# A change to a kernel

A Trainium2 kernel in Tile. Each change is traced through the code before it is run; then its result is given, and at the end why.

## The inputs

From the reference program:

~~~python
kernel_name = 'mk_prb_d1_jaxref_r4_f2f730'
~~~

The reference program's inputs, by name, type and shape:

~~~text
L0_attn_x: float32 [16, 512, 256]
L0_attn_Wq: float32 [256, 256]
L0_attn_Wk: float32 [256, 256]
L0_attn_Wv: float32 [256, 256]
L0_attn_Wo: float32 [256, 256]
L0_ffn_router_w: float32 [32, 256]
L0_ffn_router_bias: float32 [32]
L0_ffn_gate_w: float32 [32, 128, 256]
L0_ffn_up_w: float32 [32, 128, 256]
L0_ffn_down_w: float32 [32, 256, 128]
L0_ffn_sgate_w: float32 [512, 256]
L0_ffn_sup_w: float32 [512, 256]
L0_ffn_sdown_w: float32 [256, 512]
~~~

## The kernel

This version passes the check below. Parts that the changes do not touch are left out, as marked.

~~~python
from contextlib import ExitStack
import numpy as np
import concourse.bass as bass
import concourse.tile as tile
from concourse import mybir
from concourse._compat import with_exitstack
from concourse.ap import dram_disjoint_views
from concourse.masks import make_identity
F32 = mybir.dt.float32
BF16 = mybir.dt.bfloat16
I32 = mybir.dt.int32
U32 = mybir.dt.uint32
AF = mybir.ActivationFunctionType
ALU = mybir.AluOpType
AX = mybir.AxisListType
PSUM = bass.MemoryType.PSUM
DRAM = bass.MemoryType.DRAM
P = 128
B, S, D = 16, 512, 256
NT = S // P
T = B * NT
NH, DH, HP = 16, 16, 32
NC = NH * HP // P
E, H, TOPK = 32, 128, 4
HS = H * TOPK
BLK = 256
BC = BLK // P
NBLK = (B * S * TOPK + E * (BLK - 1)) // BLK
KMAX = B * S // BLK
NVIEWS = 8
EPS = 1e-5
MASKED = -1e30
LOWEST = -3e38
ROPE_BASE = 10000.0
LAG = 10
ROUNDS = B * 2 * 10
# ... lines 37 to 55 stand in the diff
    ps_k = ctx.enter_context(tc.tile_pool(name="ps_k", bufs=1, space=PSUM))
    ps_o = ctx.enter_context(tc.tile_pool(name="ps_o", bufs=1, space=PSUM))
    psum = ctx.enter_context(tc.tile_pool(name="psum", bufs=3, space=PSUM))
# ... lines 59 to 65 stand in the diff
    nc.gpsimd.memset(causal, 0.0)
    nc.gpsimd.affine_select(
        out=causal[:, S - P :], in_=causal[:, S - P :], compare_op=ALU.is_ge, fill=MASKED, base=0,
        pattern=[[-1, P]], channel_multiplier=1,
    )
    junk = const.tile([P, S], BF16, tag="junk", name="junk")
    tri = const.tile([P, P], BF16, tag="tri", name="tri")
    ones = const.tile([P, P], BF16, tag="ones", name="ones")
    nc.gpsimd.memset(ones, 1.0)
    nc.gpsimd.affine_select(
        out=tri, in_=ones, compare_op=ALU.is_gt, fill=0.0, base=0,
        pattern=[[1, P]], channel_multiplier=-1,
    )
    rw_sb = const.tile([P, 2, E], F32, tag="rw", name="rw_sb")
    rb_sb = const.tile([P, E], F32, tag="rb", name="rb_sb")
    nc.scalar.dma_start(rw_sb, rw.rearrange("(c p) e -> p c e", p=P))
    nc.scalar.dma_start(rb_sb, rb.partition_broadcast(P))
    sg_sb = const.tile([P, 2, HS], F32, tag="sg", name="sg_sb")
    su_sb = const.tile([P, 2, HS], F32, tag="su", name="su_sb")
    sd_sb = const.tile([P, HS // P, D], F32, tag="sd", name="sd_sb")
    nc.scalar.dma_start(sg_sb, sg.rearrange("(c p) h -> p c h", p=P))
    nc.scalar.dma_start(su_sb, su.rearrange("(c p) h -> p c h", p=P))
    nc.scalar.dma_start(sd_sb, sd.rearrange("(c p) d -> p c d", p=P))
    wqkv_sb = const.tile([P, 2, 3 * D], F32, tag="wqkv", name="wqkv_sb")
    wo_sb = const.tile([P, 2, D], F32, tag="wo", name="wo_sb")
    rope_sb = const.tile([P, NT, 2, DH // 2], F32, tag="rope", name="rope_sb")
    nc.scalar.dma_start(wqkv_sb, wqkv.rearrange("(c p) e -> p c e", p=P))
# ... lines 93 to 100 stand in the diff
    def sum_so_far(b, i2):
        while (b, i2) in open_sums:
            hooks["go_on"]((b, i2))
        open_sums.add((b, i2))
        return acc_d[b, i2] if added.get((b, i2)) else x_v[b][:, 2 * i2 : 2 * i2 + 2, :]
    def store_sum(b, i2, tile):
        stores[b, i2] = tile
    def issue_store(b, i2):
        n = added[b, i2] = added.get((b, i2), 0) + 1
        open_sums.discard((b, i2))
        nc.sync.dma_start(
            acc_d[b, i2] if n < 3 else out_v[b][:, 2 * i2 : 2 * i2 + 2, :], stores.pop((b, i2))
        )
    def issue_stores():
        for key in list(stores):
            issue_store(*key)
    def shared_steps(pool, b, i2, xt=None, xr=None):
        name = f"{b}_{i2}"
        hold = {"xt": xt, "xr": xr}
        def load():
            hold["xt"] = pool.tile([P, 2, 2 * P], F32, tag="sxt", name=f"sxt_{name}", bufs=3)
            nc.sync.dma_start(hold["xt"], xt_d[b][:, :, 2 * i2 * P : 2 * (i2 + 1) * P])
        def gate_up(m):
            if m == 2 and hold["xr"] is None:
                hold["xr"] = pool.tile([P, 2, D], F32, tag="sxr", name=f"sxr_{name}", bufs=3)
                nc.sync.dma_start(hold["xr"], sum_so_far(b, i2))
            if m == 0:
                hold["h"] = pool.tile([P, HS // P, 2 * P], F32, tag="hs", name=f"hs_{name}", bufs=2)
            ps = bank([P, 2, 2 * P], f"psgu_{name}_{m}")
            for u, w in ((0, sg_sb), (1, su_sb)):
                for c in range(2):
                    nc.tensor.matmul(
                        ps[:, u, :], lhsT=w[:, c, m * P : (m + 1) * P], rhs=hold["xt"][:, c, :],
                        start=(c == 0), stop=(c == 1),
                    )
            glu(pool, hold["h"][:, m, :], ps, f"s{name}_{m}")
        def down():
            hold["py"] = bank([P, 2, D], f"psd_{name}")
            down_half(0)
        def down_half(il):
            for m in range(HS // P):
                nc.tensor.matmul(
                    hold["py"][:, il, :], lhsT=hold["h"][:, m, il * P : (il + 1) * P],
                    rhs=sd_sb[:, m, :], start=(m == 0), stop=(m == HS // P - 1),
                )
            if il == 1:
                nc.vector.tensor_tensor(hold["xr"], hold["xr"], hold["py"], ALU.add)
                store_sum(b, i2, hold["xr"])
        return (
            load,
# ... lines 151 to 153 left out
    def glu(pool, dst, ps, name):
        th = pool.tile([P, 2 * P], F32, tag="th", name=f"th_{name}", bufs=3)
        nc.scalar.activation(th, ps[:, 0, :], AF.Tanh, scale=0.5)
        gs = pool.tile([P, 2 * P], F32, tag="gs", name=f"gs_{name}", bufs=3)
        nc.vector.scalar_tensor_tensor(gs, th, 1.0, ps[:, 0, :], ALU.add, ALU.mult)
        nc.vector.scalar_tensor_tensor(dst, gs, 0.5, ps[:, 1, :], ALU.mult, ALU.mult)
    def interleaved_shared(pool, halves):
        made = [shared_steps(pool, *half) for half in halves]
        out = []
        for n in range(len(made) + 1):
            dn = made[n - 1][2] if n else []
            gu = made[n][1] if n < len(made) else []
            if gu:
# ... lines 167 to 171 left out
                out.append((1.7, begin))
                out.append((1.7, gu[1]))
            if dn:
                out.append((1.7, dn[0]))
            if gu:
                out.append((1.7, gu[2]))
            if dn:
                out.append((1.7, dn[1]))
            if gu:
                out.append((1.7, gu[3]))
        return out
    early = ctx.enter_context(ExitStack())
    epool = early.enter_context(tc.tile_pool(name="early", bufs=2, side="right"))
    fixed = ctx.enter_context(tc.tile_pool(name="afix", bufs=1))
    qk = [fixed.tile([P, 2 * NH, HP], F32, tag=f"qk{i}", name=f"qk{i}") for i in range(2)]
    va = [
        [fixed.tile([P, NH, HP], F32, tag=f"va{s}{i}", name=f"va{s}{i}") for i in range(NT)]
        for s in range(2)
    ]
    top = [
        [fixed.tile([P, P], F32, tag=f"top{c}{i}", name=f"top{c}{i}") for i in range(NT)]
        for c in range(2)
    ]
    def constant_parts():
        for i in range(2):
            nc.gpsimd.memset(qk[i], 0.0)
            nc.gpsimd.memset(qk[i][:, NH:, DH : DH + 1], -1.0)
        for s in range(2):
            for i in range(NT):
                nc.gpsimd.memset(va[s][i], 0.0)
                nc.gpsimd.memset(va[s][i][:, :, DH : DH + 1], 1.0)
        for c in range(2):
            for i in range(NT):
                nc.gpsimd.memset(top[c][i], 0.0)
# ... lines 206 to 212 stand in the diff
        nc.gpsimd.memset(cum[0], 0.0)
        power = big.tile([P, NT], F32, tag="power", name="power")
        nc.gpsimd.memset(power, -0.5)
        iota_e = big.tile([P, E], F32, tag="iota_e", name="iota_e")
        nc.gpsimd.iota(
# ... lines 218 to 236 stand in the diff
            mv = work.tile([P, NT, 2], F32, tag="mv", name=f"mv_{b}")
            for i in range(NT):
                nc.vector.bn_stats(bn[:, i, :], xin[b][:, i, :])
                nc.vector.bn_aggr(mv[:, i, :], bn[:, i, :])
# ... lines 241 to 253 stand in the diff
            pt = pool.tile([P, 2, S], F32, tag=tag, name=f"ptx_{b}")
            for c in range(2):
                for i in range(NT):
                    nc.tensor.transpose(
                        pt[:, c, i * P : (i + 1) * P], xn[:, i, c * P : (c + 1) * P], ident
                    )
            xts[b] = work.tile([P, 2, S], F32, tag="xt", name=f"xt_{b}")
            nc.scalar.copy(xts[b], pt)
# ... lines 262 to 283 stand in the diff
                idxf.unsqueeze(3).to_broadcast([P, NT, TOPK, E]),
# ... lines 285 to 290 stand in the diff
            nc.gpsimd.tensor_tensor(ch, two[:, :, 0, :], two[:, :, 1, :], ALU.add)
            bf = before[b] = work.tile([P, NT, E], BF16, tag="before", name=f"before_{b}")
            nc.gpsimd.tensor_copy(bf[:, 0, :], cum[b % 2])
            for i in range(NT):
                nc.gpsimd.tensor_tensor(
                    bf[:, i + 1, :] if i + 1 < NT else cum[(b + 1) % 2],
                    bf[:, i, :], ch[:, i, :], ALU.add,
                )
        def rank(b):
            ts = slice(b * NT, (b + 1) * NT)
            pr = bank([P, NT, E], f"pr_{b}")
            nc.tensor.matmul(pr, lhsT=tri, rhs=chosen[b], start=True, stop=False)
            nc.tensor.matmul(pr, lhsT=ones, rhs=before[b], start=False, stop=True)
            picked = work.tile([P, NT, TOPK, E], F32, tag="picked", name=f"picked_{b}", bufs=2)
            nc.vector.tensor_tensor(
# ... lines 306 to 317 stand in the diff
            if it == B:
                constant_parts()
            gu, dn = [], []
            if 2 <= it < B + 2:
                b = it - 2
                steps[b] = shared_steps(epool, b, 0, xts[b][:, :, : 2 * P], xin[b][:, 0:2, :])
# ... lines 324 to 344 stand in the diff
                gu[3]()
        issue_stores()
        halves = [(b, 1) for b in range(B)]
        n1 = EARLY_SHARED - B
        fill = interleaved_shared(epool, halves[:n1])
        def fill_in(n):
            for _, step in fill[:n]:
                step()
            del fill[:n]
        pc = bank([P, E], "pc")
        nc.tensor.matmul(pc, lhsT=ones, rhs=cum[B % 2], start=True, stop=True)
        total = big.tile([P, E], F32, tag="total", name="total")
        nc.vector.tensor_copy(total, pc)
        iota_k = big.tile([P, KMAX], F32, tag="iota_k", name="iota_k")
        nc.gpsimd.iota(
            iota_k, pattern=[[BLK, KMAX]], base=0, channel_multiplier=0,
            allow_small_or_imprecise_dtypes=True,
        )
        over = big.tile([P, E, KMAX], F32, tag="over", name="over")
        nc.vector.tensor_tensor(
            over,
            total.unsqueeze(2).to_broadcast([P, E, KMAX]),
            iota_k.unsqueeze(1).to_broadcast([P, E, KMAX]),
            ALU.is_gt,
        )
        nblk = big.tile([P, E], F32, tag="nblk", name="nblk")
        nc.vector.tensor_reduce(nblk, over, AX.X, ALU.add)
        ends = [const.tile([P, E], F32, tag=f"ends{k}", name=f"ends{k}") for k in range(2)]
        nc.vector.tensor_copy(ends[0], nblk)
        end, nxt = ends
        step = 1
        while step < E:
            nc.vector.tensor_copy(nxt[:, :step], end[:, :step])
            nc.vector.tensor_tensor(nxt[:, step:], end[:, step:], end[:, : E - step], ALU.add)
            end, nxt = nxt, end
            step *= 2
        first = big.tile([P, E], BF16, tag="first", name="first")
        nc.vector.tensor_tensor(first, end, nblk, ALU.subtract)
        q = T // 4
# ... lines 384 to 390 stand in the diff
            )
            fb = work.tile([P, q * TOPK], F32, tag="fb", name=f"fb{k}", bufs=2)
            nc.vector.tensor_reduce(fb, fp, AX.X, ALU.add)
            nc.vector.scalar_tensor_tensor(
                fb, fb, float(BLK), posr[:, ts, :].rearrange("p t j -> p (t j)"),
# ... lines 396 to 412 stand in the diff
            iota_b, pattern=[[1, NBLK]], base=0, channel_multiplier=0,
            allow_small_or_imprecise_dtypes=True,
        )
        iota_p = epool.tile([P, 1], F32, tag="iota_p", name="iota_p", bufs=1)
        nc.gpsimd.iota(
# ... lines 418 to 424 stand in the diff
            past = epool.tile([P, third, E], F32, tag="past", name=f"past{k}", bufs=1)
            nc.vector.tensor_tensor(
                past,
                end.unsqueeze(1).to_broadcast([P, third, E]),
                iota_b[:, bs].unsqueeze(2).to_broadcast([P, third, E]),
                ALU.is_le,
# ... lines 431 to 453 stand in the diff
                        pt[:, dc, c * P : (c + 1) * P], rows[:, c, dc * P : (dc + 1) * P], ident
                    )
            xt[n] = pool.tile([P, 2, BLK], F32, tag="xbt", name=f"xbt_{n}", bufs=3)
            nc.scalar.copy(xt[n], pt)
        def gate_up(n):
            pg = bank([P, 2, BLK], f"pg_{n}")
            rows = xt.pop(n)
            for u in range(2):
                for dc in range(2):
                    at = (2 * u + dc) * H
                    nc.tensor.matmul(
                        pg[:, u, :], lhsT=w[n][:, at : at + H], rhs=rows[:, dc, :],
                        start=(dc == 0), stop=(dc == 1),
# ... lines 467 to 472 stand in the diff
            for c in range(BC):
                nc.tensor.matmul(
                    py[:, c, :], lhsT=h[:, c * P : (c + 1) * P], rhs=w[n][:, 2 * D :],
                    start=True, stop=True,
# ... lines 477 to 494 stand in the diff
            if 0 <= n - 1 < NBLK:
# ... lines 496 to 539 stand in the diff
                kts[b] = work.tile([P, NC, S], F32, tag="kt", name=f"kt_{b}")
                qts[b] = work.tile([P, NC, S], F32, tag="qt", name=f"qt_{b}")
            tok = slice(i * P, (i + 1) * P)
            pqk = bank([P, 2 * D], f"pqk_{b}_{i}")
            for c in range(2):
                nc.tensor.matmul(
                    pqk, lhsT=xts[b][:, c, tok], rhs=wqkv_sb[:, c, : 2 * D],
                    start=(c == 0), stop=(c == 1),
                )
            half = DH // 2
            pq3 = pqk.rearrange("p (a e) -> p a e", e=half)
            tcos = work.tile([P, 4 * NH, half], F32, tag="tcos", name=f"tcos_{b}_{i}", bufs=1)
            tsin = work.tile([P, 4 * NH, half], F32, tag="tsin", name=f"tsin_{b}_{i}", bufs=1)
            for dst, s in ((tcos, 0), (tsin, 1)):
                nc.vector.tensor_tensor(
                    dst, pq3,
                    rope_sb[:, i, s, :].unsqueeze(1).to_broadcast([P, 4 * NH, half]),
                    ALU.mult,
# ... lines 558 to 560 left out
            nc.vector.tensor_tensor(
                qk[i % 2][:, :, :half], c4[:, :, 0, :], s4[:, :, 1, :], ALU.subtract
            )
            nc.vector.tensor_tensor(
                qk[i % 2][:, :, half:DH], c4[:, :, 1, :], s4[:, :, 0, :], ALU.add
            )
        def project_v(b, i):
            tok = slice(i * P, (i + 1) * P)
            pv = bank([P, D], f"pv_{b}_{i}")
            for c in range(2):
                nc.tensor.matmul(
                    pv, lhsT=xts[b][:, c, tok], rhs=wqkv_sb[:, c, 2 * D :],
                    start=(c == 0), stop=(c == 1),
                )
            nc.scalar.copy(va[b % 2][i][:, :, :DH], pv.rearrange("p (h e) -> p h e", e=DH))
        def turn(b, i, dst, h0):
            tok = slice(i * P, (i + 1) * P)
            pt = bank([P, NC, P], f"pt_{b}_{i}_{h0}")
            for c in range(NC):
                nc.tensor.transpose(
                    pt[:, c, :],
                    qk[i % 2][:, h0 + 4 * c : h0 + 4 * c + 4, :].rearrange("p h e -> p (h e)"),
                    ident,
                )
            nc.scalar.copy(dst[b][:, :, tok], pt)
        def scores(r):
            jobs = []
            if r < ROUNDS:
                b, s = divmod(r, 20)
                p, s = divmod(s, 10)
                g0 = 0 if s % 2 == 0 else 2
                sq = ps_q.tile([P, 2, S], F32, tag="q", name=f"sq_{r}")
                jobs.append([
# ... lines 594 to 598 left out
            if r >= LAG:
                bk, sk = divmod(r - LAG, 20)
                pk, sk = divmod(sk, 10)
                k0 = 2 if sk % 2 == 0 else 0
                st = ps_k.tile([P, 2, S], F32, tag="k", name=f"sk_{r}")
                jobs.append([
                    (st[:, h, col : col + S - k * P],
# ... lines 606 to 614 left out
            if r < ROUNDS:
                for c, i, col in BLOCKS_Q[s // 2]:
                    n = (i + 1) * P
                    for h in range(2):
                        at = (g0 + h) * HP + DH
# ... lines 620 to 631 left out
        def cut():
            for pe, j in uncut:
                for _, _, col in BLOCKS_K[j]:
                    diag = pe[:, :, col : col + P]
                    nc.gpsimd.affine_select(
                        out=diag, in_=diag, compare_op=ALU.is_ge, fill=0.0, base=0,
                        pattern=[[0, 2], [1, P]], channel_multiplier=-1,
                    )
            uncut.clear()
        def maxima(b, p, c):
# ... lines 642 to 645 left out
            nc.vector.tensor_tensor(dst, dst, pt, ALU.add)
        pos_o = {}
        def values(b, p, c):
            po = ps_o.tile([P, S], F32, tag="o", name=f"po_{b}_{p}_{c}")
            for k in range(NT):
                j, col = PLACE_K[c, k]
                for g in range(4):
                    nc.tensor.matmul(
                        po[g * HP : (g + 1) * HP, k * P :],
                        lhsT=va[b % 2][k][:, 8 * p + 4 * c + g, :],
                        rhs=pes[b, p, j, g // 2][:, g % 2, col : col + S - k * P],
                        start=(k == 0), stop=(k == NT - 1), skip_group_check=True,
                    )
            oc = work.tile([P, S], F32, tag="oc", name=f"oc_{b}_{p}_{c}")
            nc.scalar.copy(oc, po)
            pos_o[b, p, c] = oc
        def normalized(b, p, c):
            oc = pos_o.pop((b, p, c))
            if c == 0:
                ots[b, p] = work.tile([P, NT, P], F32, tag="ot", name=f"ot_{b}_{p}")
            pt = bank([P, NT, P], f"pot_{b}_{p}_{c}")
            for i in range(NT):
                nc.tensor.transpose(pt[:, i, :], oc[:, i * P : (i + 1) * P], ident)
            p4 = pt.rearrange("p i (g e) -> p i g e", e=HP)
            rs = work.tile([P, NT, 4], F32, tag="rs", name=f"rs_{b}_{p}_{c}")
            nc.vector.reciprocal(rs, p4[:, :, :, DH])
            nc.vector.tensor_tensor(
# ... lines 673 to 676 left out
                rs.unsqueeze(3).to_broadcast([P, NT, 4, DH]),
                ALU.mult,
            )
        def turned(b, p):
            ot = ots.pop((b, p))
            pt = bank([P, S], f"pto_{b}_{p}")
            for i in range(NT):
                nc.tensor.transpose(pt[:, i * P : (i + 1) * P], ot[:, i, :], ident)
            oTs[b, p] = work.tile([P, S], F32, tag="oT", name=f"oT_{b}_{p}", bufs=3)
            nc.scalar.copy(oTs[b, p], pt)
        def before_finish(b, i2):
            xrs[b, i2] = work.tile([P, 2, D], F32, tag="xr", name=f"xr_{b}_{i2}")
            nc.sync.dma_start(xrs[b, i2], sum_so_far(b, i2))
        def finish(b, i2):
            xr = xrs.pop((b, i2))
            pa = bank([P, 2, D], f"pa_{b}_{i2}")
            for il in range(2):
                i = 2 * i2 + il
                for c in range(2):
                    nc.tensor.matmul(
                        pa[:, il, :], lhsT=oTs[b, c][:, i * P : (i + 1) * P], rhs=wo_sb[:, c, :],
                        start=(c == 0), stop=(c == 1),
                    )
            nc.vector.tensor_tensor(xr, xr, pa, ALU.add)
            store_sum(b, i2, xr)
        events = {}
        def at(r, cost, step):
            events.setdefault(r, []).append((cost, step))
        for b in range(B):
            for p in range(2):
                r = 20 * b + 10 * p
                at(r + 7, 0.45, lambda b=b, p=p: maxima(b, p, 0))
                at(r + 11, 0.45, lambda b=b, p=p: maxima(b, p, 1))
                for c, rv in ((0, r + LAG + 6), (1, r + LAG + 10)):
                    at(rv, 2.3, lambda b=b, p=p, c=c: values(b, p, c))
                    at(rv + 1, 0.45, lambda b=b, p=p, c=c: normalized(b, p, c))
                at(r + LAG + 12, 0.45, lambda b=b, p=p: turned(b, p))
            for i2 in range(2):
                at(20 * b + LAG + 21 + i2, 0.0, lambda b=b, i2=i2: before_finish(b, i2))
                at(20 * b + LAG + 23 + i2, 1.75, lambda b=b, i2=i2: finish(b, i2))
            if b + 1 < B:
                at(20 * b + 7, 0.0, lambda b=b: fetch(b + 1))
                for i in range(NT):
                    r = 20 * b + LAG + 1 + 2 * i
                    at(r, 1.75, lambda b=b, i=i: project(b + 1, i))
                    at(r, 0.9, lambda b=b, i=i: project_v(b + 1, i))
# ... lines 723 to 733 stand in the diff
            for j in range(TOPK):
                t = b * NT + i
                nc.gpsimd.indirect_dma_start(
                    out=views[(t * TOPK + j) % NVIEWS],
                    out_offset=bass.IndirectOffsetOnAxis(ap=pos[:, t, j : j + 1], axis=0),
                    in_=rows[b][:, i, :],
                    in_offset=None,
                )
        rows = {}
        for b in range(B):
            at(max(0, SCATTER_EVERY * (b - 1)), 0.0, lambda b=b: scatter(b, 0))
            for i in range(NT):
                at(SCATTER_EVERY * b + i * SCATTER_EVERY // NT, 0.0, lambda b=b, i=i: scatter(b, i + 1))
        fetch(0)
        done = 0
        for i in range(NT):
            project(0, i)
            project_v(0, i)
            for cost, step in fill[:2]:
                step()
# ... lines 754 to 771 stand in the diff
        hooks["go_on"] = go_on
        def begin(stage):
            for _, step in state["fill"]:
                step()
            issue_stores()
            (early if stage == 1 else state["pool"]).close()
            state["pool"] = ExitStack()
            pool = state["pool"].enter_context(
                tc.tile_pool(name=f"fill{stage}", bufs=2, side="right")
            )
            if stage == 1:
                state["fill"] = expert_steps(pool)
            else:
                state["fill"] = interleaved_shared(pool, halves[n1:])
                state["combine"] = combine_steps(pool)
            state["stage"] = stage
        last = ROUNDS + LAG + 16
        busy = [sum(c for c, _ in events.get(r, [])) + 1.3 * (r < ROUNDS + LAG) for r in range(last)]
        bounds = {0: 0, R_MOE: 1, R_LAST: 2}
        ends = {0: R_MOE, 1: R_LAST, 2: ROUNDS + 6}
        for r in range(last):
            if r in bounds:
# ... lines 794 to 796 left out
                level = (sum(c for c, _ in state["fill"]) + sum(busy[r:until])) / (until - r)
                owed = 0.0
            cut()
            if r < ROUNDS + LAG:
                scores(r)
            issue_stores()
            owed = owed + level - busy[r] if r < ROUNDS + 6 else 1e9
            todo = list(events.get(r, []))
            while state["fill"] and owed > state["fill"][0][0] / 2:
                cost, step = state["fill"].pop(0)
                step()
                owed -= cost
                if todo:
                    todo.pop(0)[1]()
# ... lines 811 to 820 stand in the diff
    import concourse.bacc as bacc
    from concourse.bass_utils import run_bass_kernel_spmd
    given = {k: np.asarray(v) for k, v in inputs.items()}
    def heads_first(name):
        return given[name].transpose(0, 2, 1).reshape(E, 2, P, H).transpose(0, 2, 1, 3).reshape(E, P, D)
    inv = (1.0 / ROPE_BASE ** (np.arange(0, DH, 2, dtype=np.float32) / DH)).astype(np.float32)
    angle = np.outer(np.arange(S, dtype=np.float32), inv)
    arrays = {
        "x": given["L0_attn_x"],
        "wqkv": np.concatenate([given[f"L0_attn_W{c}"].T for c in "qkv"], axis=1),
        "wo": given["L0_attn_Wo"].T,
        "rope": np.stack([np.cos(angle), np.sin(angle)], axis=1).astype(np.float32),
        "rw": given["L0_ffn_router_w"].T,
        "rb": given["L0_ffn_router_bias"],
        "wexp": np.concatenate(
# ... lines 836 to 840 left out
            axis=2,
        ).reshape(E * P, 3 * D),
        "sg": given["L0_ffn_sgate_w"].T,
        "su": given["L0_ffn_sup_w"].T,
        "sd": given["L0_ffn_sdown_w"].T,
# ... lines 846 to 852 left out
    out = nc.dram_tensor("out", (B, S, D), F32, kind="ExternalOutput").ap()
# ... lines 854 to 856 left out
~~~

## The check

Each version is built for the chip and then run in the instruction-level simulator with its race detector on. The run must end, and the outputs must be finite and agree with the reference within bounds. A version can fail by a data race, a semaphore race, a deadlock, NaN or inf, wrong values, a read of memory that it has not written, or a refusal by the build. The simulator fills memory that was never written with NaN and refuses most reads of bytes that still belong to an earlier tile. Tile gives a tile its slot at its first write; tiles of one tag take their slots in the order in which the code first writes them, while other ready work may be reordered; a deadlock over slots is found when the kernel is built.

## Change 1, to the kernel above

~~~diff
--- before.py
+++ after.py
@@ -37,19 +37,20 @@
 BLOCKS_Q = [[(0, 3, 0)], [(0, 2, 0), (0, 0, 384)], [(0, 1, 0), (1, 1, 256)], [(1, 3, 0)], [(1, 2, 0), (1, 0, 384)]]
 BLOCKS_K = [[(0, 0, 0)], [(0, 1, 0), (0, 3, 384)], [(0, 2, 0), (1, 2, 256)], [(1, 0, 0)], [(1, 1, 0), (1, 3, 384)]]
 PLACE_K = {(c, k): (j, col) for j, blocks in enumerate(BLOCKS_K) for c, k, col in blocks}
-SCATTER_EVERY = 6
-R_MOE = 98
-R_LAST = 240
-EARLY_SHARED = 24
+SCATTER_EVERY = 7
+R_MOE = 114
+R_LAST = 298
+EARLY_SHARED = 28
+W_AT, E_AT, ID_AT, ROW = D, D + TOPK, D + 2 * TOPK, 272
 @with_exitstack
 def block_kernel(ctx: ExitStack, tc, x, wqkv, wo, rope, rw, rb, wexp, sg, su, sd, out):
     nc = tc.nc
     ctx.enter_context(tc.manual_schedule())
     const = ctx.enter_context(tc.tile_pool(name="const", bufs=1))
     dram = ctx.enter_context(tc.tile_pool(name="dram", bufs=1, space=DRAM))
-    xs = dram.tile([NBLK * BLK, D], F32, tag="xs", name="xs")
-    ys = dram.tile([NBLK * BLK, D], F32, tag="ys", name="ys")
-    xn_d = dram.tile([B, P, NT, D], F32, tag="xn_d", name="xn_d")
+    xs = dram.tile([NBLK * BLK, ROW], F32, tag="xs", name="xs")
+    moe = [dram.tile([B * S + P, D], F32, tag=f"moe{c}", name=f"moe{c}") for c in range(BC)]
+    xn_d = dram.tile([B, P, NT, ROW], F32, tag="xn_d", name="xn_d")
     xt_d = dram.tile([B, P, 2, S], F32, tag="xt_d", name="xt_d")
     acc_d = dram.tile([B, 2, P, 2, D], F32, tag="acc_d", name="acc_d")
     ps_q = ctx.enter_context(tc.tile_pool(name="ps_q", bufs=1, space=PSUM))
@@ -59,7 +60,7 @@
     x_v = x.rearrange("b (i p) d -> b p i d", p=P)
     out_v = out.rearrange("b (i p) d -> b p i d", p=P)
     xs_v = xs.rearrange("(n p c) d -> n p c d", p=P, c=BC)
-    ys_v = ys.rearrange("(n p c) d -> n p c d", p=P, c=BC)
+    moe_v = [m[: B * S, :].rearrange("(b i p) d -> b p i d", b=B, p=P) for m in moe]
     ident = const.tile([P, P], F32, tag="ident", name="ident")
     make_identity(nc, ident)
     causal = const.tile([P, S], BF16, tag="causal", name="causal")
@@ -93,8 +94,8 @@
     nc.scalar.dma_start(wo_sb, wo.rearrange("(c p) e -> p c e", p=P))
     nc.scalar.dma_start(rope_sb, rope.rearrange("(i p) s e -> p i s e", p=P))
     pos = const.tile([P, T, TOPK], I32, tag="pos", name="pos")
-    wtop = const.tile([P, T, TOPK], F32, tag="wtop", name="wtop")
     widx = const.tile([P, NBLK], I32, tag="widx", name="widx")
+    bexp = const.tile([P, NBLK], F32, tag="bexp", name="bexp")
     def bank(shape, name):
         return psum.tile(shape, F32, tag="m", name=name)
     added, open_sums, hooks, stores = {}, set(), {}, {}
@@ -206,7 +207,6 @@
     with ExitStack() as phase:
         big = phase.enter_context(tc.tile_pool(name="route", bufs=1))
         work = phase.enter_context(tc.tile_pool(name="lnwork", bufs=3))
-        top8 = big.tile([P, T, 8], F32, tag="top8", name="top8")
         hot = big.tile([P, T, TOPK, E], BF16, tag="hot", name="hot")
         posr = big.tile([P, T, TOPK], F32, tag="posr", name="posr")
         cum = [big.tile([P, E], BF16, tag=f"cum{k}", name=f"cum{k}") for k in range(2)]
@@ -218,19 +218,25 @@
             iota_e, pattern=[[1, E]], base=0, channel_multiplier=0,
             allow_small_or_imprecise_dtypes=True,
         )
-        zero = big.tile([P, 8 * D], F32, tag="zero", name="zero")
-        nc.vector.memset(zero, 0.0)
-        zeros = list(range(0, NBLK, 4))
+        ids = big.tile([P, T + 1], I32, tag="ids", name="ids")
+        nc.gpsimd.iota(ids, pattern=[[P, T + 1]], base=0, channel_multiplier=1)
+        empty = big.tile([P, 2, BC, ROW], F32, tag="empty", name="empty")
+        nc.vector.memset(empty, 0.0)
+        nc.gpsimd.tensor_copy(
+            empty[:, :, :, ID_AT].bitcast(I32),
+            ids[:, T : T + 1].unsqueeze(2).to_broadcast([P, 2, BC]),
+        )
+        zeros = list(range(0, NBLK, 2))
         xin, xts, chosen, before = {}, {}, {}, {}
         def load(b):
-            xin[b] = work.tile([P, NT, D], F32, tag="xin", name=f"xin_{b}", bufs=8)
+            xin[b] = work.tile([P, NT, D], F32, tag="xin", name=f"xin_{b}", bufs=6)
             nc.sync.dma_start(xin[b], x_v[b])
         def clear(b):
             for n in zeros[b * len(zeros) // B : (b + 1) * len(zeros) // B]:
-                m = min(4, NBLK - n)
+                m = min(2, NBLK - n)
                 nc.sync.dma_start(
-                    xs[n * BLK : (n + m) * BLK, :].rearrange("(p r) d -> p (r d)", p=P),
-                    zero[:, : m * BC * D],
+                    xs_v[n : n + m].rearrange("n p c d -> p n (c d)"),
+                    empty[:, :m].rearrange("p n c d -> p n (c d)"),
                 )
         def norm(b):
             bn = work.tile([P, NT, 6], F32, tag="bn", name=f"bn_{b}")
@@ -241,13 +247,16 @@
             rs = work.tile([P, NT], F32, tag="rs", name=f"rs_{b}")
             nc.gpsimd.tensor_scalar_add(rs, mv[:, :, 1], EPS)
             nc.gpsimd.tensor_tensor(rs, rs, power, ALU.pow)
-            xn = work.tile([P, NT, D], F32, tag="xn", name=f"xn_{b}")
+            xn = work.tile([P, NT, ROW], F32, tag="xn", name=f"xn_{b}", bufs=4)
             for i in range(NT):
                 nc.gpsimd.tensor_scalar(
-                    xn[:, i, :], xin[b][:, i, :], mv[:, i, 0:1], rs[:, i : i + 1],
+                    xn[:, i, :D], xin[b][:, i, :], mv[:, i, 0:1], rs[:, i : i + 1],
                     ALU.subtract, ALU.mult,
                 )
-            nc.sync.dma_start(xn_d[b], xn)
+            nc.gpsimd.memset(xn[:, :, ID_AT + 1 :], 0.0)
+            nc.gpsimd.tensor_copy(
+                xn[:, :, ID_AT].bitcast(I32), ids[:, b * NT : (b + 1) * NT]
+            )
             return xn
         def turn(b, xn):
             pool, tag = ((ps_q, "q"), (ps_k, "k"))[b % 2]
@@ -262,22 +271,31 @@
             nc.scalar.dma_start(xt_d[b], xts[b])
         def route(b):
             ts = slice(b * NT, (b + 1) * NT)
-            pl = bank([P, NT, E], f"pl_{b}")
-            for i in range(NT):
-                for c in range(2):
+            pl = bank([P, P], f"pl_{b}")
+            for c in range(2):
+                for i in range(NT):
                     nc.tensor.matmul(
-                        pl[:, i, :], lhsT=xts[b][:, c, i * P : (i + 1) * P], rhs=rw_sb[:, c, :],
-                        start=(c == 0), stop=(c == 1),
+                        pl[i * E : (i + 1) * E, :], lhsT=rw_sb[:, c, :],
+                        rhs=xts[b][:, c, i * P : (i + 1) * P],
+                        start=(c == 0), stop=(c == 1), skip_group_check=True,
                     )
+            lt = work.tile([P, P], F32, tag="lt", name=f"lt_{b}", bufs=2)
+            nc.scalar.copy(lt, pl)
+            logits[b] = lt
+        def choose(b):
+            ts = slice(b * NT, (b + 1) * NT)
+            pl = bank([P, NT, E], f"plt_{b}")
+            nc.tensor.transpose(pl.rearrange("p i e -> p (i e)"), logits.pop(b), ident)
             lg = work.tile([P, NT, E], F32, tag="lg", name=f"lg_{b}")
             nc.vector.tensor_tensor(
                 lg, pl, rb_sb.unsqueeze(1).to_broadcast([P, NT, E]), ALU.add
             )
             idx8 = work.tile([P, NT, 8], U32, tag="idx8", name=f"idx8_{b}")
+            top8 = top8s[b] = work.tile([P, NT, 8], F32, tag="top8", name=f"top8_{b}")
             for i in range(NT):
-                nc.vector.max(top8[:, b * NT + i, :], lg[:, i, :])
-                nc.vector.max_index(idx8[:, i, :], top8[:, b * NT + i, :], lg[:, i, :])
-            idxf = work.tile([P, NT, TOPK], F32, tag="idxf", name=f"idxf_{b}")
+                nc.vector.max(top8[:, i, :], lg[:, i, :])
+                nc.vector.max_index(idx8[:, i, :], top8[:, i, :], lg[:, i, :])
+            idxf = xns[b][:, :, E_AT : E_AT + TOPK]
             nc.vector.tensor_copy(idxf, idx8[:, :, :TOPK])
             nc.vector.tensor_tensor(
                 hot[:, ts, :, :],
@@ -285,6 +303,11 @@
                 iota_e.unsqueeze(1).unsqueeze(1).to_broadcast([P, NT, TOPK, E]),
                 ALU.is_equal,
             )
+            wt = wts[b] = work.tile([P, NT, TOPK], F32, tag="wt", name=f"wt_{b}")
+            nc.vector.tensor_tensor(
+                wt, top8[:, :, :TOPK], top8[:, :, 0:1].to_broadcast([P, NT, TOPK]), ALU.subtract
+            )
+            nc.scalar.activation(wt, wt, AF.Exp)
             two = work.tile([P, NT, 2, E], BF16, tag="two", name=f"two_{b}")
             nc.gpsimd.tensor_tensor(two, hot[:, ts, 0:2, :], hot[:, ts, 2:4, :], ALU.add)
             ch = chosen[b] = work.tile([P, NT, E], BF16, tag="chosen", name=f"chosen_{b}")
@@ -306,12 +329,24 @@
                 picked, hot[:, ts, :, :], pr.unsqueeze(2).to_broadcast([P, NT, TOPK, E]), ALU.mult
             )
             nc.vector.tensor_reduce(posr[:, ts, :], picked, AX.X, ALU.add)
-        xns, steps = {}, {}
-        for b in range(3):
+            wt = wts.pop(b)
+            ssum = work.tile([P, NT], F32, tag="ssum", name=f"ssum_{b}")
+            nc.vector.tensor_reduce(ssum, wt, AX.X, ALU.add)
+            nc.vector.tensor_scalar_max(ssum, ssum, 1e-12)
+            nc.vector.reciprocal(ssum, ssum)
+            xn = xns.pop(b)
+            nc.vector.tensor_tensor(
+                xn[:, :, W_AT : W_AT + TOPK], wt,
+                ssum.unsqueeze(2).to_broadcast([P, NT, TOPK]), ALU.mult,
+            )
+            nc.sync.dma_start(xn_d[b], xn)
+        xns, steps, logits, top8s, wts = {}, {}, {}, {}, {}
+        for b in range(2):
             load(b)
         for it in range(B + 3):
-            if it + 3 < B:
-                load(it + 3)
+            issue_stores()
+            if it + 2 < B:
+                load(it + 2)
             if it < B:
                 xns[it] = norm(it)
                 clear(it)
@@ -324,21 +359,22 @@
                 gu = steps[b][1]
             if it >= 3:
                 dn = steps.pop(it - 3)[2]
-            issue_stores()
             if gu:
                 gu[0]()
             if 1 <= it < B + 1:
-                turn(it - 1, xns.pop(it - 1))
+                turn(it - 1, xns[it - 1])
             if dn:
                 dn[0]()
             if gu:
                 gu[1]()
             if dn:
                 dn[1]()
+            if 1 <= it < B + 1:
+                route(it - 1)
             if gu:
                 gu[2]()
             if 1 <= it < B + 1:
-                route(it - 1)
+                choose(it - 1)
             if 2 <= it < B + 2:
                 rank(it - 2)
             if gu:
@@ -384,7 +420,7 @@
         for k in range(4):
             fill_in(2)
             ts = slice(k * q, (k + 1) * q)
-            fp = work.tile([P, q * TOPK, E], BF16, tag="fp", name=f"fp{k}", bufs=2)
+            fp = work.tile([P, q * TOPK, E], BF16, tag="fp", name=f"fp{k}", bufs=1)
             nc.vector.tensor_tensor(
                 fp, hot[:, ts, :, :].rearrange("p t j e -> p (t j) e"),
                 first.unsqueeze(1).to_broadcast([P, q * TOPK, E]), ALU.mult,
@@ -396,17 +432,6 @@
                 ALU.mult, ALU.add,
             )
             nc.vector.tensor_copy(pos[:, ts, :].rearrange("p t j -> p (t j)"), fb)
-        nc.vector.tensor_tensor(
-            wtop, top8[:, :, 0:TOPK], top8[:, :, 0:1].to_broadcast([P, T, TOPK]), ALU.subtract
-        )
-        nc.scalar.activation(wtop, wtop, AF.Exp)
-        ssum = big.tile([P, T], F32, tag="ssum", name="ssum")
-        nc.vector.tensor_reduce(ssum, wtop, AX.X, ALU.add)
-        nc.vector.tensor_scalar_max(ssum, ssum, 1e-12)
-        nc.vector.reciprocal(ssum, ssum)
-        nc.vector.tensor_tensor(
-            wtop, wtop, ssum.unsqueeze(2).to_broadcast([P, T, TOPK]), ALU.mult
-        )
     def block_experts():
         iota_b = epool.tile([P, NBLK], F32, tag="iota_b", name="iota_b", bufs=1)
         nc.gpsimd.iota(
@@ -418,7 +443,6 @@
             iota_p, pattern=[[0, 1]], base=0, channel_multiplier=1,
             allow_small_or_imprecise_dtypes=True,
         )
-        bexp = epool.tile([P, NBLK], F32, tag="bexp", name="bexp", bufs=1)
         third = NBLK // 3
         def part(k):
             bs = slice(k * third, (k + 1) * third)
@@ -431,23 +455,37 @@
             )
             nc.vector.tensor_reduce(bexp[:, bs], past, AX.X, ALU.add)
         def result():
-            nc.vector.tensor_scalar(bexp, bexp, float(E - 1), float(P), ALU.min, ALU.mult)
-            nc.vector.tensor_scalar_add(bexp, bexp, iota_p)
-            nc.vector.tensor_copy(widx, bexp)
-        return [lambda k=k: part(k) for k in range(3)] + [result]
+            nc.vector.tensor_scalar_min(bexp, bexp, float(E - 1))
+            at = epool.tile([P, NBLK], F32, tag="at", name="at", bufs=1)
+            nc.vector.tensor_scalar(at, bexp, float(P), iota_p, ALU.mult, ALU.add)
+            nc.vector.tensor_copy(widx, at)
+        none = epool.tile([P, 4 * D], F32, tag="none", name="none", bufs=1)
+        nc.vector.memset(none, 0.0)
+        def clear(n):
+            for m in moe:
+                nc.sync.dma_start(
+                    m[n * 4 * P : min((n + 1) * 4 * P, B * S + P), :].rearrange(
+                        "(p r) d -> p (r d)", p=P
+                    ),
+                    none[:, : min(4, T + 1 - 4 * n) * D],
+                )
+        return (
+            [lambda k=k: part(k) for k in range(3)] + [result]
+            + [lambda n=n: clear(n) for n in range((T + 4) // 4)]
+        )
     def expert_steps(pool):
-        w, xb, xt, ht = {}, {}, {}, {}
+        w, xb, xt, ht, wrow, ybs = {}, {}, {}, {}, {}, {}
         def fetch(n):
             w[n] = pool.tile([P, 3 * D], F32, tag="w", name=f"w_{n}", bufs=5)
             nc.gpsimd.indirect_dma_start(
                 out=w[n], out_offset=None, in_=wexp,
                 in_offset=bass.IndirectOffsetOnAxis(ap=widx[:, n : n + 1], axis=0),
             )
-            xb[n] = pool.tile([P, BC, D], F32, tag="xb", name=f"xb_{n}", bufs=5)
+            xb[n] = pool.tile([P, BC, ROW], F32, tag="xb", name=f"xb_{n}", bufs=7)
             nc.sync.dma_start(xb[n], xs_v[n])
         def turned(n):
             pt = bank([P, 2, BLK], f"pxt_{n}")
-            rows = xb.pop(n)
+            rows = xb[n]
             for c in range(BC):
                 for dc in range(2):
                     nc.tensor.transpose(
@@ -467,6 +505,13 @@
                     )
             ht[n] = pool.tile([P, BLK], F32, tag="ht", name=f"ht_{n}", bufs=3)
             glu(pool, ht[n], pg, f"e{n}")
+            four = pool.tile([P, BC, TOPK], F32, tag="four", name=f"four_{n}", bufs=2)
+            nc.vector.scalar_tensor_tensor(
+                four, xb[n][:, :, E_AT : E_AT + TOPK], bexp[:, n : n + 1],
+                xb[n][:, :, W_AT : W_AT + TOPK], ALU.is_equal, ALU.mult,
+            )
+            wrow[n] = pool.tile([P, BC], F32, tag="wrow", name=f"wrow_{n}", bufs=3)
+            nc.vector.tensor_reduce(wrow[n], four, AX.X, ALU.add)
         def down(n):
             py = bank([P, BC, D], f"py_{n}")
             h = ht.pop(n)
@@ -477,18 +522,32 @@
                 )
             w.pop(n)
             yb = pool.tile([P, BC, D], F32, tag="yb", name=f"yb_{n}", bufs=3)
-            nc.scalar.copy(yb, py)
-            nc.scalar.dma_start(ys_v[n], yb)
+            weight = wrow.pop(n)
+            for c in range(BC):
+                nc.scalar.mul(yb[:, c, :], py[:, c, :], weight[:, c : c + 1])
+            ybs[n] = yb
+        def add_up(n):
+            yb, rows = ybs.pop(n), xb.pop(n)
+            for c in range(BC):
+                nc.gpsimd.indirect_dma_start(
+                    out=moe[c],
+                    out_offset=bass.IndirectOffsetOnAxis(
+                        ap=rows[:, c, ID_AT : ID_AT + 1].bitcast(I32), axis=0
+                    ),
+                    in_=yb[:, c, :], in_offset=None, compute_op=ALU.add,
+                )
         def first(n):
             if n == -2:
                 for k in range(3):
                     fetch(k)
             elif 0 <= n + 3 < NBLK and n >= 0:
                 fetch(n + 3)
+            if 0 <= n - 2 < NBLK:
+                add_up(n - 2)
             if 0 <= n < NBLK:
                 gate_up(n)
         out = []
-        for n in range(-2, NBLK + 1):
+        for n in range(-2, NBLK + 2):
             out.append((1.75 if 0 <= n < NBLK else 0.0, lambda n=n: first(n)))
             if 0 <= n + 2 < NBLK:
                 out.append((0.45, lambda n=n: turned(n + 2)))
@@ -496,44 +555,28 @@
                 out.append((0.9, lambda n=n: down(n - 1)))
         return out
     def combine_steps(pool):
-        xr, gathered = {}, []
-        def step(b, i):
-            if b == B:
-                while gathered:
-                    add(*gathered.pop(0))
-                return
-            i2, il = divmod(i, 2)
-            if il == 0:
-                xr[b, i2] = pool.tile([P, 2, D], F32, tag="cxr", name=f"cxr_{b}_{i2}", bufs=4)
-                nc.sync.dma_start(xr[b, i2], sum_so_far(b, i2))
-            if len(gathered) > 1:
-                add(*gathered.pop(0))
-            t = b * NT + i
-            yg = pool.tile([P, TOPK, D], F32, tag="yg", name=f"yg_{t}", bufs=4)
-            for j in range(TOPK):
-                nc.gpsimd.indirect_dma_start(
-                    out=yg[:, j, :], out_offset=None, in_=ys,
-                    in_offset=bass.IndirectOffsetOnAxis(ap=pos[:, t, j : j + 1], axis=0),
-                )
-            gathered.append((b, i, yg))
-        def add(b, i, yg):
-            t = b * NT + i
-            i2, il = divmod(i, 2)
-            for j in range(TOPK):
-                nc.vector.scalar_tensor_tensor(
-                    xr[b, i2][:, il, :], yg[:, j, :], wtop[:, t, j : j + 1], xr[b, i2][:, il, :],
-                    ALU.mult, ALU.add,
-                )
-            if il == 1:
-                store_sum(b, i2, xr.pop((b, i2)))
-        return [((b, i // 2), lambda b=b, i=i: step(b, i)) for b in range(B) for i in range(NT)] + [
-            ((B, 0), lambda: step(B, 0))
+        held = {}
+        def load(b, i2):
+            held[b, i2] = [
+                pool.tile([P, 2, D], F32, tag=f"c{k}", name=f"c{k}_{b}_{i2}", bufs=4)
+                for k in range(1 + BC)
+            ]
+            nc.sync.dma_start(held[b, i2][0], sum_so_far(b, i2))
+            for c in range(BC):
+                nc.sync.dma_start(held[b, i2][1 + c], moe_v[c][b][:, 2 * i2 : 2 * i2 + 2, :])
+        def add(b, i2):
+            xr, *parts = held.pop((b, i2))
+            for part in parts:
+                nc.vector.tensor_tensor(xr, xr, part, ALU.add)
+            store_sum(b, i2, xr)
+        return [
+            (load if k == 0 else add, (b, i2)) for b in range(B) for i2 in range(2) for k in range(2)
         ]
     with ExitStack() as phase:
         work = phase.enter_context(tc.tile_pool(name="awork", bufs=2))
         xts, kts, qts, ots, oTs, pes, xrs = {}, {}, {}, {}, {}, {}, {}
         def fetch(b):
-            xts[b] = work.tile([P, 2, S], F32, tag="xt", name=f"axt_{b}", bufs=1)
+            xts[b] = fixed.tile([P, 2, S], F32, tag="axt", name=f"axt_{b}", bufs=1)
             nc.sync.dma_start(xts[b], xt_d[b])
         def project(b, i):
             if i == 0:
@@ -723,11 +766,11 @@
                     at(r + 1, 0.45, lambda b=b, i=i: turn(b + 1, i, qts, 0))
                     at(r + 1, 0.45, lambda b=b, i=i: turn(b + 1, i, kts, NH))
         for k, step in enumerate(block_experts()):
-            at(2 * k + 1, 0.0, step)
+            at(2 * k + 1 if k < 4 else 5 * k - 10, 0.0, step)
         views = dram_disjoint_views(xs, NVIEWS)
         def scatter(b, part):
             if part == 0:
-                rows[b] = epool.tile([P, NT, D], F32, tag="rows", name=f"rows_{b}", bufs=3)
+                rows[b] = epool.tile([P, NT, ROW], F32, tag="rows", name=f"rows_{b}", bufs=3)
                 nc.gpsimd.dma_start(rows[b], xn_d[b])
                 return
             i = part - 1
@@ -754,18 +797,21 @@
             del fill[:2]
             turn(0, i, qts, 0)
             turn(0, i, kts, NH)
-        state = {"stage": 0, "fill": fill, "pool": None, "combine": [], "half": None}
+        state = {"stage": 0, "fill": fill, "pool": None, "combine": []}
+        half_way = []
         def combine():
-            if state["combine"]:
-                key, step = state["combine"][0]
-                if key not in open_sums or state["half"] == key:
-                    del state["combine"][0]
-                    state["half"] = None if state["half"] else key
-                    step()
+            ready = list(half_way)
+            half_way.clear()
+            if state["combine"] and state["combine"][0][1] not in open_sums:
+                load, key = state["combine"].pop(0)
+                load(*key)
+                half_way.append(state["combine"].pop(0))
+            for add, key in ready:
+                add(*key)
         def go_on(key):
             if key in stores:
                 issue_store(*key)
-            elif state["half"] == key or not state["fill"]:
+            elif any(k == key for _, k in half_way) or not state["fill"]:
                 combine()
             else:
                 state["fill"].pop(0)[1]()
@@ -811,10 +857,9 @@
             for _, step in todo:
                 step()
             if state["stage"] == 2:
-                for _ in range(3 * T if r >= ROUNDS + 4 else 1):
+                for _ in range(2 if r < ROUNDS + LAG else 2 * B):
                     combine()
-                    if r >= ROUNDS + 4:
-                        issue_stores()
+                    issue_stores()
         issue_stores()
         state["pool"].close()
 def kernel(**inputs):
~~~

### Trace

1. The diff in order.
 - Constants: SCATTER_EVERY 7, R_MOE 114, R_LAST 298, EARLY_SHARED 28, ROW 272 with fields W_AT=256, E_AT=260, ID_AT=264.
 - DRAM: `xs` and `xn_d` rows widen; `ys` becomes `moe[0..1]` of 8320 rows. `wtop` goes and `bexp` joins const.
 - Route phase: `ids`, `empty`; `xin` bufs 6, `xn` bufs 4; `route` split into `route` (column tiles, `lt`) and `choose` (`plt`, `top8`, `wt`); `rank` writes the weights and stores `xn_d`; `issue_stores` moves to the loop head; `fp` bufs 1.
 - `block_experts`: `at`, `none`, 17 clears of `moe`.
 - Experts: `xb` bufs 7, `four`, `wrow`, scaled `yb`, `add_up` as an accumulating scatter.
 - Combine: `c0..c2`, `half_way`, `go_on`. `axt` moves to `fixed`. Event rounds and the combine rate change.

2. Row clearing. NBLK = 40928//256 = 159, so `zeros` has 80 entries, 5 per batch. The last is n=158 with m=1. Both sides are [128, m, 544]. `ids[p,t]` = 128t+p; padding gets 8192+p, inside 8320 rows. GpSimd touches only SBUF here. Closed.

3. Who writes all 272 columns of `xn`? `[:D]` by `tensor_scalar`, 260..263 by `idxf` in `choose`, 256..259 by `rank`, 264 by the copy, 265..271 by the memset. The store stands after them in `rank`. `xn_b` lives from trip b to b+2, and slot reuse comes at b+4. Closed.

4. `xin` with 6 slots: `down_half(1)` for b runs in trip b+3. The store is issued at the head of trip b+4, before `load(b+6)` of the same trip. The moved `issue_stores()` makes it exact.

5. `route`: four outputs at partitions 0, 32, 64, 96 of one bank, each with its own start. The Trainium skill's PSUM page says the bits clear per bank × written quadrant, so the four open groups do not disturb each other. `pl[i*32+e, p]` transposed gives `[p, (i e)]`, which `lg` expects.

6. `moe` clears: n=0..15 take 512 rows (r=4), n=16 takes 128 rows, `none[:, :256]`. They are issued at rounds 10..90, before `early` closes at 114. The last scatter is at 105+5=110.

7. Are indices unique in one accumulate? A block holds one expert's tokens, each once; padding has 8192+p, one per partition. The DMA page asks for exactly that. Successive accumulates name the same tile `moe[c]`, so Tile orders them. Padding weight is 0, even where E=0 equals expert 0. Closed.

8. Expert slots: at `first(m)`, `fetch(m+3)` reuses the slot of m-4, whose `add_up` was issued at m-2. `wrow`, `yb` (3) reuse later than their last read. The last trip n=160 adds block 158. `bexp` is written at rounds 1..7 and read from 114.

9. Space: the fill pool's peak was stage 2 at 26624+24576=51200. Now stage 1 is 15360+15232+6144+9216+6144 plus under 200, about 52.2 KiB-thousand bytes. Const shrinks by 384 and `axt` only moves against `awork`. Net growth is under 1 KiB; the whole total cannot be formed.

10. The new R_LAST moves shared halves against attention events. `halves[12:]` is (12,1), (13,1), (14,1), (15,1). Attention opens the same sums: `before_finish(14,1)` at 280+10+21+1=312, `finish(14,1)` at 314. Can `gate_up(2)` of (14,1), which calls `sum_so_far`, fall between?

11. The order of fill costs: block 0 has 4 steps, blocks 1..3 have 6 each, block 4 has 2; 24×1.7=40.8. For (14,1) the block starts at 17.0; begin, gu1, dn0 of (13,1), then gu2 with 22.1 spent before it.

12. Busy over 298..325: base 28×1.3=36.4. Extras: .9 (298), 2.3 (300), .9 (301), .45 (302), 2.3 (306), .9 (307), 2.3 (310), .9 (311), .45 (312), 1.75 (313), 1.75 (314), 2.3 (316), .9 (317), 2.3 (320), .9 (321), .45 (322) = 21.75. Total 58.15. level = 98.95/28 = 3.534.

13. Condition for gu2: owed > 0.85. At 313: 56.54-33.95-22.1=0.49, no. At 314: 60.08-37.0-22.1=0.98, yes. dn0 ran at 312 (22.11-20.4=1.7). So at 314 gu2 is the first step, and the loop runs `step()` before `todo.pop(0)[1]()`, the first event of the round, `finish(14,1)`.

14. Inside gu2, `hold["xr"] = pool.tile(...)` is assigned, then `sum_so_far(14,1)` is evaluated. The key is in `open_sums` since 312. `go_on`: not in `stores`; not in `half_way`, since combine takes only keys that are not open; fill is not empty. So it executes `state["fill"].pop(0)[1]()` repeatedly: dn1 of (13,1), gu3 of (14,1), begin and gu1 of (15,1), then dn0 of (14,1).

15. dn0 of (14,1) multiplies `hold["h"][:, m, ...]` for m=0..3. m=2 is written by the `glu` at the end of the suspended gu2, so those bytes have no write under this tile. `hs` has 2 slots, so they hold (12,1)'s data. Then gu2 of (15,1) passes, its key being closed until 332. dn1 of (14,1) executes `tensor_tensor(hold["xr"], hold["xr"], ...)` on an `sxr` tile whose DMA has not been issued. Its `store_sum` finally ends the loop.

16. Could an unseen line close this? Lines 167 to 171 build `begin`, and 794 to 796 start a stage; the printed costs and the level formula fix the timing unless a hidden entry has its own cost. The margin is 0.13.

17. Weighing: routing, ids, accumulates and slots hold. The deterministic order at round 314 makes a matmul and a vector add read tile bytes never written for that tile. The forecast is a refused read of stale or unwritten bytes; wrong sums of (14,1) would come only later.

Verdict before the run: it reads memory that it has not written, or goes out of bounds (chance of passing: 30 in 100).

### Result

The version read memory that it had not written, or went out of bounds.

~~~text
RuntimeError: Attempt to read data for sbuf tensor hs_14_1_19461 (id: 2820) accessed memory that's potentially conflicting with
  - hs_12_1_18909 (line 129, id: 2715)
~~~

## Trying a fix

Steps 13 to 15 found it: `hs_14_1` is read where only `hs_12_1` wrote, because `go_on` runs fill steps while `gate_up(2)` of (14,1) is suspended. `go_on` must instead run the pending `finish`; its later event must return, and `before_finish` must register only once its sum is free.

~~~diff
--- before.py
+++ after.py
@@ -729,7 +729,10 @@
             nc.scalar.copy(oTs[b, p], pt)
         def before_finish(b, i2):
+            so_far = sum_so_far(b, i2)
             xrs[b, i2] = work.tile([P, 2, D], F32, tag="xr", name=f"xr_{b}_{i2}")
-            nc.sync.dma_start(xrs[b, i2], sum_so_far(b, i2))
+            nc.sync.dma_start(xrs[b, i2], so_far)
         def finish(b, i2):
+            if (b, i2) not in xrs:
+                return
             xr = xrs.pop((b, i2))
             pa = bank([P, 2, D], f"pa_{b}_{i2}")
@@ -812,4 +815,6 @@
             if key in stores:
                 issue_store(*key)
+            elif key in xrs:
+                finish(*key)
             elif any(k == key for _, k in half_way) or not state["fill"]:
                 combine()
~~~

A shared half that finds its sum held by attention now gets `finish`, then `issue_store`, and no fill step overtakes it. At 312 `turned(14, 1)` stands before `before_finish(14, 1)`, so both `oTs` exist. No tile is added and `gate_up` takes its bank only afterwards. The residual risk is a race or wrong sum in the accumulating scatters or the combine that this read hid; a pass is likely. Chance of passing: 85 in 100.

The patched version passed the check.

The run confirms that the refused read is gone and that no second fault stood behind it in this check; the patched version was not run on a chip. The patch cures the fault: the sum's holder now completes before any later fill step. It gives up only the fixed place of `finish`, which may now run inside a fill step. No run tested the reordering in `before_finish` alone.

## Why change 1 failed

The rule comes from the code: the fill steps of one half have to run in order, and a step that waits for a sum has not yet produced what the next steps of its half read. So such a wait must not run later steps of its own half; the patch runs the holder's `finish` instead.

In the first kernel the same lines were likely protected by timing alone (not recounted). A chip would be harmed too (not run): the read stands before the write in program order, so stale values enter the sum.

The trace in hindsight. The trace's forecast was right, and steps 13 to 15 decided it. Recounted: 24 steps cost 40.8, busy is 58.15, level is 98.95/28 = 3.534, and owed is 0.49 at 313 and 0.98 at 314 against 0.85. One slip, in step 15: "Its `store_sum` finally ends the loop". `store_sum` only fills `stores`; the next `go_on` calls `issue_store`, whose `open_sums.discard` ends it. Step 16 admits the unprinted lines of `begin` and of the stage start; the result settles that they do not prevent the fault. The second bad read that step 15 foresaw, the `sxr` tile added into before its load, has the same origin. No message showed it, and the patched version avoids it because the load is issued before any later fill step runs.

To carry over. When stage bounds or the order of work change in a generator whose steps can call the step list again while waiting for a key, work out who holds each key at that moment, and whether the re-entered steps need data the suspended step has not yet produced.
